# A change to a kernel

A Trainium2 kernel in Tile. Each change is traced through the code before it is run; then its result is given, and at the end why.

## The inputs

From the reference program:

~~~python
kernel_name = 'mk_decoder_preln_d2_seqx_r4_2c236e'
~~~

The reference program's inputs, by name, type and shape:

~~~text
x: float32 [2, 1024, 256]
ctx_768: float32 [2, 64, 192]
mask_BxS2_bk0: bool [2, 64]
L0_attn_ln1_g: float32 [256]
L0_attn_ln1_b: float32 [256]
L0_attn_wq: float32 [256, 256]
L0_attn_wk: float32 [256, 256]
L0_attn_wv: float32 [256, 256]
L0_attn_wo: float32 [256, 256]
L0_attn_bo: float32 [256]
L0_attn_ln2_g: float32 [256]
L0_attn_ln2_b: float32 [256]
L0_attn_w_ff1: float32 [256, 1024]
L0_attn_b_ff1: float32 [1024]
L0_attn_w_ff2: float32 [1024, 256]
L0_attn_b_ff2: float32 [256]
L0_attn_w_d: float32 [256, 256]
L0_attn_b_d: float32 [256]
L0_xattn_ln_x_g: float32 [192]
L0_xattn_ln_x_b: float32 [192]
L0_xattn_ln_l_g: float32 [256]
L0_xattn_ln_l_b: float32 [256]
L0_xattn_qn_g: float32 [64]
L0_xattn_kn_g: float32 [64]
L0_xattn_Wq: float32 [256, 256]
L0_xattn_Wkv: float32 [512, 192]
L0_xattn_Wlkv: float32 [512, 256]
L0_xattn_Wo: float32 [256, 256]
L0_xattn_bo: float32 [256]
L0_ffn_wf: float32 [256, 256]
L0_ffn_uf: float32 [256, 256]
L0_ffn_bf: float32 [256]
L0_ffn_wi: float32 [256, 256]
L0_ffn_ui: float32 [256, 256]
L0_ffn_bi: float32 [256]
L0_ffn_wc: float32 [256, 256]
L0_ffn_uc: float32 [256, 256]
L0_ffn_bc: float32 [256]
L0_ffn_wo: float32 [256, 256]
L0_ffn_uo: float32 [256, 256]
L0_ffn_bo: float32 [256]
L0_ffn_in_c: float32 [256]
L1_attn_Wqkv: float32 [16, 256, 48]
L1_attn_bqkv: float32 [16, 48]
L1_attn_Wout: float32 [256, 256]
L1_attn_bout: float32 [256]
L1_xattn_wq: float32 [256, 256]
L1_xattn_bq: float32 [256]
L1_xattn_wk: float32 [192, 256]
L1_xattn_bk: float32 [256]
L1_xattn_wv: float32 [192, 256]
L1_xattn_bv: float32 [256]
L1_xattn_wo: float32 [256, 256]
L1_xattn_bo: float32 [256]
L1_ffn_router_w: float32 [256, 8]
L1_ffn_w0_kernel: float32 [8, 256, 1368]
L1_ffn_w1_kernel: float32 [8, 256, 1368]
L1_ffn_wo_kernel: float32 [8, 1368, 256]
~~~

## The kernel

This version passes the check below. Parts that the changes do not touch are left out, as marked.

~~~python
from contextlib import ExitStack, contextmanager
from itertools import chain, zip_longest
import concourse.bass as bass
import concourse.tile as tile
from concourse import mybir
from concourse.masks import make_identity
from concourse._compat import with_exitstack
F32 = mybir.dt.float32
BF16 = mybir.dt.bfloat16
U8 = mybir.dt.uint8
AF = mybir.ActivationFunctionType
ALU = mybir.AluOpType
AX = mybir.AxisListType
P = 128
B, N, D = 2, 1024, 256
NT = B * N // P
TB = N // P
DC = D // P
CTX, CK, CP = 64, 192, 96
FF = 1024
EPS = 1e-5
NEG = -1e30
G, E, C, SG = 8, 8, 64, 256
HID = 1368
AWAY = 1024
# ... lines 26 to 38 left out
    plan, at = {}, 0
# ... lines 40 to 53 left out
        for name, (at, ch, cols) in plan.items()
    }
def drain(steps):
    for _ in steps:
        pass
class Core:
# ... lines 60 to 71 left out
    def t(self):
        return self.ps.tile([P, 512], F32, tag="t", bufs=self.count["t"], name="ps_t")
    def o(self):
        return self.ps.tile([P, 512], F32, tag="o", bufs=self.count["o"], name="ps_o")
    def small(self, shape, tag, bufs=4):
        return self.tiny.tile(shape, F32, tag=tag, bufs=bufs, name=tag)
    def evac(self, out, in_):
# ... lines 79 to 81 left out
        else:
            self.nc.scalar.copy(out, in_)
    def vec(self, name, i=0, parts=P):
        at = VEC[name][0] + i
        return self.vecs[:parts, at : at + 1]
    def affine(self, out, in_, scale, bias, kc):
        if kc % 2 == 0:
            self.nc.vector.tensor_scalar(out, in_, scale, bias, ALU.mult, ALU.add)
        else:
            self.nc.scalar.activation(out, in_, AF.Identity, bias=bias, scale=scale)
    def rsqrt(self, v, n, parts=P):
        nc = self.nc
        if n <= 8:
            y = self.small([P, n], f"rs_y{n}")
            nc.gpsimd.tensor_tensor(y[:parts], v, self.minus_half[:parts, :n], ALU.pow)
            return y
        sd = self.small([P, n], f"rs_sd{n}")
        y = self.small([P, n], f"rs_y{n}")
        t = self.small([P, n], f"rs_t{n}")
        nc.scalar.activation(sd[:parts], v, AF.Sqrt)
        nc.vector.reciprocal(y[:parts], sd[:parts])
        nc.vector.tensor_mul(t[:parts], y[:parts], y[:parts])
        nc.vector.tensor_mul(t[:parts], t[:parts], v)
        nc.vector.tensor_scalar(t[:parts], t[:parts], -0.5, 1.5, ALU.mult, ALU.add)
        nc.vector.tensor_mul(y[:parts], y[:parts], t[:parts])
        return y
    def ln_stats(self, rows, n, twice=False, parts=P):
        nc = self.nc
        st = self.small([P, n, 6], f"ln_st{n}")
        mv = self.small([P, n, 2], f"ln_mv{n}")
        for i in range(n):
            nc.vector.bn_stats(st[:parts, i, :], rows(i))
        for i in range(n):
            nc.vector.bn_aggr(mv[:parts, i, :], st[:parts, i, :])
        ve = self.small([P, n], f"ln_ve{n}")
        nc.vector.tensor_scalar_add(ve[:parts], mv[:parts, :, 1], EPS)
        r = self.rsqrt(ve[:parts], n, parts)
        if not twice:
            return mv, r
        u = self.small([P, n], f"ln_u{n}")
        nc.vector.tensor_mul(u[:parts], r[:parts], r[:parts])
        nc.vector.tensor_mul(u[:parts], u[:parts], mv[:parts, :, 1])
        nc.vector.tensor_scalar_add(u[:parts], u[:parts], EPS)
        r2 = self.rsqrt(u[:parts], n, parts)
        rr = self.small([P, n], f"ln_rr{n}")
        nc.vector.tensor_mul(rr[:parts], r2[:parts], r[:parts])
        return mv, r, rr
    def ln_apply(self, out, in_, mv, r, i):
        self.nc.vector.tensor_scalar(
            out, in_, mv[:, i, 0:1], r[:, i : i + 1], ALU.subtract, ALU.mult
        )
    def feature_major(self, rows, dst, put=None):
        for kc in range(DC):
            tb = self.t()
            for i in range(4):
                self.nc.tensor.transpose(tb[:, i * P : (i + 1) * P], rows(i)[:, kc * P : (kc + 1) * P], self.ident)
            if put is None:
                self.evac(dst[:, kc, :], tb)
            else:
                put(dst[:, kc, :], tb, kc)
# ... lines 142 to 144 left out
    def add_row(self, four, name):
        self.nc.gpsimd.tensor_tensor(four, four, self.row(name).unsqueeze(1).to_broadcast([P, 4, D]), ALU.add)
# ... lines 147 to 151 left out
def norm_rows(k, pool, x, g, twice=False, bufs=2):
    rows = lambda i: x[:, 4 * g + i, :]
    got = k.ln_stats(rows, 4, twice)
    r = got[-1]
    xh = pool.tile([P, 4, D], F32, tag="xh", bufs=bufs, name="xh")
    for i in range(4):
        k.ln_apply(xh[:, i, :], rows(i), got[0], r, i)
    return xh
class Linear:
# ... lines 161 to 170 left out
    def turned(self, rows, out, put):
        k = self.k
        for kc in range(DC):
            tb = k.t()
            for i in range(4):
                k.nc.tensor.transpose(tb[:, i * P : (i + 1) * P], rows[:, i, kc * P : (kc + 1) * P], k.ident)
            put(out[:, kc, :], tb, kc)
    def norm(self, b, half):
# ... lines 179 to 183 left out
        mv, r, rr = k.ln_stats(rows, 4, twice=True)
        xh = self.rows4("xh").rearrange("p (t d) -> p t d", d=D)
        for i in range(4):
            k.ln_apply(xh[:, i, :], rows(i), mv, rr, i)
        self.turned(
            xh, self.hT[b][:, :, half * 512 : (half + 1) * 512],
            lambda out, in_, kc: k.affine(out, in_, k.vec("ln1_g", kc), k.vec("ln1_b", kc), kc),
        )
        for i in range(4):
            k.ln_apply(self.h0[:, 4 * g + i, :], rows(i), mv, r, i)
    def keys(self, b):
        k, nc, w = self.k, self.k.nc, self.w
        scale = 64.0 ** -0.25
        hT = self.hT[b]
        kT = self.kT[b] = self.long("kT")
        for mc in range(DC):
# ... lines 200 to 209 left out
            m = k.small([P, 1], "k_m")
            nc.vector.tensor_reduce(m, s, AX.X, ALU.max, negate=True)
            nc.vector.tensor_scalar_mul(m, m, scale)
            nc.scalar.activation(
                kT[:, mc, :], s, AF.Exp, bias=m, scale=scale, accum_out=self.ksum[:, b, mc : mc + 1]
            )
        nc.vector.reciprocal(self.ksum[:, b, :], self.ksum[:, b, :])
# ... lines 217 to 230 left out
    def values(self, b):
        vr = self.vr[b] = self.own.tile([P, TB, D], F32, tag="vr", bufs=2, name="vr")
        for g in range(2):
            s = self.rows_of(b, g, "wv")
            self.k.nc.scalar.copy(vr[:, 4 * g : 4 * g + 4, :].rearrange("p t d -> p (t d)"), s)
    def queries(self, b):
        k, nc = self.k, self.k.nc
        scale = 64.0 ** -0.25
        qT = self.qT[b] = self.long("qT")
        for g in range(2):
# ... lines 241 to 243 left out
            m, sm = k.small([P, 16], "q_m"), k.small([P, 16], "q_s")
            nc.vector.tensor_reduce(m, s, AX.X, ALU.max)
            nc.vector.tensor_tensor(q3, s, m.unsqueeze(2).to_broadcast([P, 16, 64]), ALU.subtract)
            nc.scalar.activation(qe, qe, AF.Exp, scale=scale)
            nc.vector.tensor_reduce(sm, q3, AX.X, ALU.add)
            nc.vector.reciprocal(sm, sm)
            nc.vector.tensor_tensor(q3, q3, sm.unsqueeze(2).to_broadcast([P, 16, 64]), ALU.mult)
# ... lines 251 to 254 left out
    def context(self, b):
# ... lines 256 to 258 left out
        for at in range(0, TB, 4):
# ... lines 260 to 270 left out
        for pr in range(DC):
            for i in range(TB):
                nc.tensor.matmul(
                    t[:, pr * P : (pr + 1) * P],
                    lhsT=vr[:, i, pr * P : (pr + 1) * P],
                    rhs=krs[i // 4][:, i % 4, pr * P : (pr + 1) * P],
# ... lines 277 to 279 left out
        for hh in range(2):
            sl = slice(hh * 64, hh * 64 + 64)
            nc.vector.tensor_copy(c[sl, :, sl], t[sl, : DC * P].rearrange("p (r d) -> p r d", r=DC)[:, :, sl])
        t = k.t()
        for pr in range(DC):
            nc.tensor.matmul(
                t[:, pr * D : (pr + 1) * D], lhsT=c[:, pr, :], rhs=w["wo"][:, pr, :], start=True, stop=True
            )
        wc = self.wc[b] = self.own.tile([P, DC, D], F32, tag=f"wc{b}", bufs=1, name=f"wc{b}")
        sums = self.ksum[:, b, :]
        nc.vector.scalar_tensor_tensor(
            wc[:64, 0, :], t[:64, :D], sums[:64, 0:1], k.row("bo")[:64], ALU.mult, ALU.add
        )
        nc.vector.tensor_scalar_mul(wc[64:, 0, :], t[64:, :D], sums[64:, 0:1])
        nc.vector.tensor_scalar_mul(wc[:, 1, :], t[:, D:], sums[:, 1:2])
    def attend(self, b):
        k, nc = self.k, self.k.nc
        for g in range(2):
            s = k.s()
            for i in range(4):
                at = (4 * g + i) * P
                for pr in range(DC):
                    nc.tensor.matmul(
                        s[:, i * D : (i + 1) * D],
                        lhsT=self.qT[b][:, pr, at : at + P],
                        rhs=self.wc[b][:, pr, :],
                        start=(pr == 0),
                        stop=(pr == DC - 1),
# ... lines 308 to 310 left out
    def front(self, g):
# ... lines 312 to 314 left out
        mv, r = k.ln_stats(rows, 4)
        xh = self.four("xh").rearrange("p (t d) -> p t d", d=D)
        for i in range(4):
            k.ln_apply(xh[:, i, :], rows(i), mv, r, i)
        hT = self.ffT[g] = self.four("hT2").rearrange("p (c n) -> p c n", c=DC)
        self.turned(
            xh, hT, lambda out, in_, kc: k.affine(out, in_, k.vec("ln2_g", kc), k.vec("ln2_b", kc), kc)
        )
    def back(self, g):
# ... lines 324 to 337 left out
        for f2 in range(4):
            fT = self.pool.tile([P, 2, 512], F32, tag="fT", bufs=4, name="fT")
            for i in range(2):
                tb = k.t()
                fc = 2 * f2 + i
                for kc in range(DC):
                    nc.tensor.matmul(
                        tb,
# ... lines 346 to 350 left out
                nc.scalar.activation(fT[:, i, :], tb, AF.Gelu_apprx_tanh, bias=k.vec("b_ff1", fc))
# ... lines 352 to 365 left out
        oT = self.four("oT").rearrange("p (c n) -> p c n", c=DC)
        for dc in range(DC):
            nc.scalar.activation(
                oT[:, dc, :], out[:, dc * 512 : (dc + 1) * 512], AF.Identity, bias=k.vec("b_ff2", dc)
# ... lines 370 to 372 left out
        nc.vector.tensor_tensor(four, four, k.row("b_d").unsqueeze(1).to_broadcast([P, 4, D]), ALU.add)
        s = k.f()
        for i in range(4):
            for c in range(DC):
                nc.tensor.matmul(
                    s[:, i * D : (i + 1) * D],
                    lhsT=oT[:, c, i * P : (i + 1) * P],
# ... lines 380 to 385 left out
    def attention(self, own):
# ... lines 387 to 408 left out
        drain(self.back(0))
        self.attend(1)
    def rest(self):
        drain(self.back(1))
        for g in range(2, 4):
            self.front(g)
class Latent:
# ... lines 416 to 418 left out
    def __init__(self, k, x, wt, pool):
# ... lines 420 to 423 left out
        self.pair1 = tile("pair1", [P, P])
        self.pair1h = tile("pair1h", [P, P], BF16)
        self.ones_h = tile("ones_h", [P, P], BF16)
        self.ident_h = tile("ident_h", [P, P], BF16)
        nc.gpsimd.memset(self.pair1, 0.0)
        for hh in range(2):
            sl = slice(hh * 64, hh * 64 + 64)
            nc.gpsimd.memset(self.pair1[sl, sl], 1.0)
        nc.gpsimd.tensor_copy(self.pair1h, self.pair1)
        nc.gpsimd.memset(self.ones_h, 1.0)
        nc.gpsimd.tensor_copy(self.ident_h, k.ident)
        self.parts = []
        for i in range(2):
# ... lines 437 to 447 stand in the diff
        cr = tile("cr", [P, CK])
        nc.sync.dma_start(out=cr, in_=ctx)
        m8 = tile("m8", [P, B * CTX], U8)
        nc.sync.dma_start(out=m8, in_=mask[0].partition_broadcast(P))
        self.mrow = tile("mrow", [P, B, CTX])
        nc.vector.tensor_copy(self.mrow.rearrange("p b n -> p (b n)"), m8)
        nc.vector.tensor_scalar(self.mrow, self.mrow, 1.0, -NEG, ALU.subtract, ALU.mult)
        c8 = tile("c8", [P, B], U8)
        for hh in range(2):
            for b in range(B):
                nc.sync.dma_start(
                    out=c8[hh * 64 : hh * 64 + 64, b : b + 1],
# ... lines 460 to 463 left out
        nc.vector.tensor_scalar(self.mcol, self.mcol, 1.0, -NEG, ALU.subtract, ALU.mult)
# ... lines 465 to 468 left out
        mv, r = k.ln_stats(lambda i: cr, 1)
        nc.vector.tensor_scalar(cr, cr, mv[:, 0, 0:1], r[:, 0:1], ALU.subtract, ALU.mult)
        yield
        tb = k.t()
        for kc in range(2):
            nc.tensor.transpose(tb[:CP, kc * P : (kc + 1) * P], cr[:, kc * CP : (kc + 1) * CP], k.ident)
        xcT = tile("xcT", [CP, 2, B, 2, CTX])
        for kc in range(2):
            for d in range(2):
                k.affine(
                    xcT[:, kc, :, d, :],
                    tb[:CP, kc * P : (kc + 1) * P].rearrange("p (b n) -> p b n", b=B),
# ... lines 481 to 483 left out
        for b in range(B):
            tb = k.t()
            for kc in range(2):
                nc.tensor.matmul(
                    tb,
# ... lines 489 to 494 left out
            sq = pool.tile([P, D], F32, tag="cksq", bufs=2, name="cksq")
            nc.scalar.copy(kt, tb[:, :D])
            for hh in range(2):
                sl = slice(hh * 64, hh * 64 + 64)
                nc.vector.tensor_copy(
                    self.vbd[sl, b, :, hh, :],
                    tb[sl, D:].rearrange("p (r h d) -> p r h d", h=2, d=64)[:, :, hh, :],
                )
            yield
            nc.vector.tensor_mul(sq, kt, kt)
            ss = k.small([P, 4], "ss4")
            nc.vector.tensor_reduce(ss, sq.rearrange("p (h d) -> p h d", d=64), AX.X, ALU.add)
            nc.vector.tensor_scalar(ss, ss, 1.0 / 64, 1e-16, ALU.mult, ALU.max)
            ri = k.rsqrt(ss, 4)
            k3 = kt.rearrange("p (h d) -> p h d", d=64)
            nc.vector.tensor_tensor(k3, k3, ri.unsqueeze(2).to_broadcast([P, 4, 64]), ALU.mult)
            tb = k.t()
            for pr in range(2):
                nc.tensor.transpose(tb[:, pr * P : (pr + 1) * P], kt[:, pr * P : (pr + 1) * P], k.ident)
            for hh in range(2):
                sl = slice(hh * 64, hh * 64 + 64)
                nc.vector.tensor_scalar_mul(
                    self.kbd[sl, b, :, hh, :],
                    tb[sl, : 2 * P].rearrange("p (r d n) -> p r d n", r=2, d=2)[:, :, hh, :],
                    self.gk[sl],
                )
            yield
# ... lines 522 to 529 stand in the diff
                for i in range(4):
                    at = (kc * 4 + i) * P
                    nc.tensor.transpose(s[:, at : at + P], xh[:, i, kc * P : (kc + 1) * P], k.ident)
            for kc in range(DC):
                k.affine(
# ... lines 535 to 543 stand in the diff
                for kc in range(DC):
                    nc.tensor.matmul(
                        s[:, i * 512 : (i + 1) * 512],
                        lhsT=lnT[:, kc, (t + i) * P : (t + i + 1) * P],
                        rhs=w["qk"][:, kc, :],
                        start=(kc == 0),
                        stop=(kc == DC - 1),
                    )
# ... lines 552 to 559 stand in the diff
        vr = self.vr[b] = keep.tile([P, TB, D], F32, tag="vr", bufs=1, name="vr")
        for t in range(0, TB, 4):
            s = k.s()
            for i in range(4):
                for kc in range(DC):
                    nc.tensor.matmul(
                        s[:, i * D : (i + 1) * D],
                        lhsT=lnT[:, kc, (t + i) * P : (t + i + 1) * P],
                        rhs=w["v"][:, kc, :],
                        start=(kc == 0),
                        stop=(kc == DC - 1),
# ... lines 571 to 578 stand in the diff
                q3, q3, ri[:, t * 8 : (t + 4) * 8].unsqueeze(2).to_broadcast([P, 32, 64]), ALU.mult
            )
            yield
        for pr in range(2):
            u = 2 * b + pr
            for tiles, name, at, g in ((self.q, "qT", 0, self.gq), (self.kt, "kT", D, self.gk)):
                dst = tiles[u] = keep.tile([P, N], F32, tag=name, bufs=2, name=name)
                s = k.s()
                for t in range(TB):
                    nc.tensor.transpose(
                        s[:, t * P : (t + 1) * P], qk[:, t, at + pr * P : at + (pr + 1) * P], k.ident
                    )
                nc.scalar.activation(dst, s, AF.Copy, scale=g)
                if pr:
# ... lines 593 to 595 left out
    def maxima(self, u):
        k, nc, pool = self.k, self.k.nc, self.late
        b, pr = divmod(u, 2)
        q, kt = self.q[u], self.kt[u]
        part = pool.tile([P, 3, TB, 2], F32, tag="part", bufs=2, name="part")
        for j in range(2):
            s = k.s()
            for i in range(4):
                nc.tensor.matmul(
                    s[:, i * P : (i + 1) * P],
                    lhsT=q[:, (4 * j + i) * P : (4 * j + i + 1) * P],
                    rhs=self.kbd[:, b, pr].rearrange("p h n -> p (h n)"),
                    start=(i == 0),
                    stop=(i == 3),
                    skip_group_check=True,
                )
            s3 = s[:, :512].rearrange("p (g n) -> p g n", n=CTX)
            nc.vector.tensor_tensor(
                s3, s3, self.mrow[:, b].unsqueeze(1).to_broadcast([P, 8, CTX]), ALU.add
            )
            nc.vector.tensor_reduce(
                part[:, 2, 4 * j : 4 * j + 4, :].rearrange("p t h -> p (t h)"), s3, AX.X, ALU.max, negate=True
            )
            yield
        for qt in range(TB):
            for half in range(2):
                s = k.s()
                s3 = s.rearrange("p (h n) -> p h n", h=2)
                for hh in range(2):
                    rows = slice(hh * 64, hh * 64 + 64)
# ... lines 626 to 632 left out
                nc.vector.tensor_reduce(part[:, half, qt, :], s3, AX.X, ALU.max, negate=True)
                yield
        m = pool.tile([P, TB, 2], F32, tag="m", bufs=2, name="m")
        nc.vector.tensor_tensor(m, part[:, 0], part[:, 1], ALU.min)
        nc.vector.tensor_tensor(m, m, part[:, 2], ALU.min)
# ... lines 638 to 642 left out
    def augment(self, u):
        k, nc, pool = self.k, self.k.nc, self.late
        tb = k.t().bitcast(BF16)
        mp = self.parts[u % 2].rearrange("p t h c -> p t (h c)")
        for t in range(TB):
            nc.tensor.transpose(tb[:, t * P : (t + 1) * P], mp[:, t, :], self.ident_h)
        rows = self.rows[u] = pool.tile([P, N], BF16, tag="mrows", bufs=2, name="mrows")
        nc.vector.tensor_copy(rows, tb)
    def product(self):
        k, nc, pool = self.k, self.k.nc, self.late
        u, j, kk, first, last, pT, acc = self.waiting.pop(0)
        b, pr = divmod(u, 2)
        if first:
            self.o = k.o()
        if kk < TB:
            for hh in range(2):
                h = 2 * pr + hh
                nc.tensor.matmul(
                    self.o[hh * 64 : hh * 64 + 64, :],
                    lhsT=self.vr[b][:, kk, h * 64 : (h + 1) * 64],
                    rhs=pT[:, hh, :],
                    start=first,
                    stop=last,
                    skip_group_check=True,
                )
        else:
            nc.tensor.matmul(
                self.o, lhsT=self.vbd[:, b, pr].rearrange("p h d -> p (h d)"), rhs=pT[:, 0, :],
                start=first, stop=last, skip_group_check=True,
            )
            self.text_pT = pT
# ... lines 674 to 690 stand in the diff
        q, kt, rows = self.q[u], self.kt[u], self.rows[u]
        for j in range(2):
            cols = slice(j * 512, (j + 1) * 512)
            acc = pool.tile([P, 2, 512], F32, tag="acc", bufs=2, name="acc")
            for n, kk in enumerate([TB] + list(range(TB))):
                s = k.s()
                pT = pool.tile([P, 2, 512], F32, tag="pT", bufs=5, name="pT")
                if kk == TB:
                    nc.tensor.matmul(
                        s[:, :512], lhsT=self.kbd[:, b, pr].rearrange("p h n -> p (h n)"), rhs=q[:, cols],
                        start=True, stop=False,
                    )
                    nc.tensor.matmul(s[:, :512], lhsT=self.pair1h, rhs=rows[:, cols], start=False, stop=True)
                    nc.scalar.activation(pT[:, 0, :], s[:, :512], AF.Exp, bias=self.mcol[:, b : b + 1])
                else:
                    s3 = s.rearrange("p (h n) -> p h n", h=2)
                    for i in range(2):
                        for hh in range(2):
                            hr = slice(hh * 64, hh * 64 + 64)
                            nc.tensor.matmul(
                                s3[:, hh, :],
                                lhsT=self.ones_h[hr, :] if i else kt[hr, kk * P : (kk + 1) * P],
                                rhs=rows[hr, cols] if i else q[hr, cols],
                                start=(i == 0),
                                stop=(i == 1),
                            )
                    nc.scalar.activation(pT, s3, AF.Exp)
                    if n == 1:
                        before = pT
# ... lines 720 to 725 stand in the diff
                yield
    def finish(self, b):
        k, nc, x = self.k, self.k.nc, self.x
        for j in range(2):
            s = k.s()
            for i in range(4):
                for c in range(DC):
                    nc.tensor.matmul(
                        s[:, i * D : (i + 1) * D],
                        lhsT=self.oT[(b, j)][:, c, i * P : (i + 1) * P],
                        rhs=self.w["wo"][:, c, :],
                        start=(c == 0),
                        stop=(c == DC - 1),
                    )
            four = x[:, b * TB + 4 * j : b * TB + 4 * j + 4, :]
            nc.vector.tensor_tensor(four, four, s.rearrange("p (t d) -> p t d", t=4), ALU.add)
            yield
    def start(self, ctx, mask):
        text, prepare = self.text(ctx, mask), self.prepare(0)
        next(text)
# ... lines 746 to 748 left out
    def run(self, late):
        def drain(steps):
            for _ in steps:
                pass
        self.late, self.oT = late, {}
# ... lines 754 to 756 left out
        def max_step():
# ... lines 758 to 763 left out
            next(ahead)
            made += 1
            if i == n - 1:
                drain(ahead)
# ... lines 768 to 775 left out
        for u in range(units):
# ... lines 777 to 779 left out
            for i in range(n):
                if u == 2 and i == 4:
                    side = self.finish(0)
                if u != 0 or i < n - self.LEAD:
                    max_step()
                next(attend)
                next(side, None)
                if u + 1 < units and i == n - self.LEAD + 2:
                    self.augment(u + 1)
            drain(attend)
            if u == 0:
                drain(side)
                for _ in range(self.LEAD):
                    max_step()
# ... lines 794 to 800 stand in the diff
    xT = pool.tile([P, DC, B * N], F32, tag="xT", bufs=1, name="xT")
    for g in range(NT // 4):
        xh = norm_rows(k, pool, x, g)
        k.feature_major(lambda i: xh[:, i, :], xT[:, :, g * 512 : (g + 1) * 512])
    gb = pool.tile([P, 3, DC], F32, tag="gb", bufs=1, name="gb")
    for gi, (u, bias) in enumerate((("uf", "bf"), ("ui", "bi"), ("uc", "bc"))):
        for mc in range(DC):
            o = k.t()
            for kc in range(DC):
                nc.tensor.matmul(
                    o[:, 0:1],
                    lhsT=w[u][:, kc, mc * P : (mc + 1) * P],
# ... lines 813 to 816 left out
            nc.vector.tensor_add(gb[:, gi, mc : mc + 1], o[:, 0:1], k.vec(bias, mc))
    state = None
    for step in range(2):
        new = pool.tile([P, DC, N], F32, tag="state", bufs=2, name="state")
        for nb in range(2):
            cols = slice(nb * 512, (nb + 1) * 512)
            for mc in range(DC):
                gates = []
                for gi, (wn, un, bias) in enumerate((("wf", "uf", "bf"), ("wi", "ui", "bi"), ("wc", "uc", "bc"))):
# ... lines 826 to 838 left out
                    nc.scalar.activation(
                        gt, o, AF.Tanh if gi == 2 else AF.Sigmoid,
                        bias=k.vec(bias, mc) if step else gb[:, gi, mc : mc + 1],
# ... lines 842 to 849 left out
                else:
                    nc.vector.scalar_tensor_tensor(
                        new[:, mc, cols], f, k.vec("in_c", mc), i, ALU.mult, ALU.add
# ... lines 853 to 856 left out
        for t in range(NT):
            rows = slice((t % TB) * P, (t % TB + 1) * P)
# ... lines 859 to 870 left out
class Causal:
# ... lines 872 to 880 left out
        at = VEC["sq_b"][0]
# ... lines 882 to 892 left out
    def prepare(self, b):
# ... lines 894 to 898 left out
        for g in range(2):
            xh = norm_rows(k, pool, x, 2 * b + g, bufs=1)
# ... lines 901 to 903 left out
            for kc in range(DC):
                for i in range(4):
                    at = (kc * 4 + i) * P
                    nc.tensor.transpose(s[:, at : at + P], xh[:, i, kc * P : (kc + 1) * P], k.ident)
            nc.scalar.copy(xT[:, :, g * 512 : (g + 1) * 512], s.rearrange("p (c n) -> p c n", c=DC))
            yield
        for t in range(0, TB, 4):
# ... lines 911 to 920 left out
            nc.vector.tensor_tensor(
                vr[:, t : t + 4, :, :16],
                s.rearrange("p (t h d) -> p t h d", t=4, d=16),
                self.bv.rearrange("p (h d) -> p h d", d=16).unsqueeze(1).to_broadcast([P, 4, 16, 16]),
                ALU.add,
            )
            yield
    def project(self, u):
        k, nc, pool = self.k, self.k.nc, self.pool
        b, grp = divmod(u, 4)
        for name, tiles, bias, scale in (
            ("k", self.kt, k.vec("sk_b", grp), 1.0),
            ("q", self.q, self.qb[:, grp : grp + 1], 0.25),
        ):
# ... lines 935 to 945 left out
            nc.scalar.activation(dst, s, AF.Identity, bias=bias, scale=scale)
            yield
    def plan(self):
        b = []
        for j in range(2):
            for kk in list(range(4 * j, 4 * j + 4)) + list(range(4 * j)):
                b += [(j, kk, pr, max(0, kk * P - j * 512)) for pr in (1, 0)]
        left = [(qt, half, pr) for qt in range(TB) for half in range(qt // 4 + 1) for pr in range(2)]
        wide = lambda qt, half: min(512, (qt + 1) * P - half * 512)
        a = [None] * len(b)
        for i, (_, _, pr, q0) in enumerate(b):
            at = (i + self.LEAD) % len(b)
            pick = next(
                e for e in left if wide(*e[:2]) == 512 - q0 and e[2] != pr and (e[0] < 4) == (at < 8)
# ... lines 960 to 963 left out
    def maxima(self, u):
        k, nc, pool = self.k, self.k.nc, self.pool
        q, kt, m = self.q[u], self.kt[u], self.mneg[u % 2]
        part = pool.tile([P, 2, 4, 4], F32, tag="part", bufs=2, name="part")
        for qt, half, pr, n in self.a:
# ... lines 969 to 971 left out
            for hh in range(2):
                rows = slice((2 * pr + hh) * 32, (2 * pr + hh) * 32 + 32)
# ... lines 974 to 980 left out
            if at + n == (qt + 1) * P:
                nc.vector.tensor_tensor(
                    s3[:, :, n - P : n],
                    s3[:, :, n - P : n],
                    k.causal.unsqueeze(1).to_broadcast([P, 2, P]),
                    ALU.add,
                )
            two = slice(2 * pr, 2 * pr + 2)
            out = m[:, qt, two, AUG] if qt < 4 else part[:, half, qt - 4, two]
            nc.vector.tensor_reduce(out, s3[:, :, :n], AX.X, ALU.max, negate=True)
            yield
        nc.vector.tensor_tensor(m[:, 4:, :, AUG], part[:, 0], part[:, 1], ALU.min)
    def augment(self, u, half):
# ... lines 994 to 999 left out
        nc.vector.tensor_tensor(q, q, s[:, :512], ALU.add)
    def product(self):
# ... lines 1002 to 1006 left out
        cols = slice(q0, 512) if first else slice(mid, 512) if self.half else slice(q0, mid)
        for hh in range(4):
            nc.tensor.matmul(
# ... lines 1010 to 1014 left out
                skip_group_check=True,
# ... lines 1016 to 1020 left out
        if last:
            nc.scalar.copy(oS[:, grp, j * 512 : (j + 1) * 512], self.o)
    def attend(self, u):
# ... lines 1024 to 1029 left out
        for j, kk, pr, q0 in self.b:
            if pr:
                pts = {}
            pT = pts[pr] = self.late.tile([P, 2, 512], F32, tag="pT", bufs=7, name="pT")
            heads = []
            for hh in range(2):
                rows = slice((2 * pr + hh) * 32, (2 * pr + hh) * 32 + 32)
# ... lines 1037 to 1047 left out
            if kk >= 4 * j:
                nc.gpsimd.affine_select(
                    out=pT[:, :, q0 : q0 + P], in_=pT[:, :, q0 : q0 + P], compare_op=ALU.is_ge,
                    fill=0.0, base=0, pattern=[[0, 2], [1, P]], channel_multiplier=-1,
# ... lines 1052 to 1054 left out
            if pr == 0:
# ... lines 1056 to 1058 left out
    def finish(self, b):
        k, nc, pool, x = self.k, self.k.nc, self.pool, self.x
        oS = self.oS[b]
        for t in range(0, TB, 2):
            s = k.s()
            for i in range(2):
                for grp in range(4):
                    at = i * 512 + grp * P
                    nc.tensor.transpose(s[:, at : at + P], oS[:, grp, (t + i) * P : (t + i + 1) * P], k.ident)
            s3 = s.rearrange("p (t h d) -> p t h d", t=2, d=32)
            rd = k.small([P, 2, 16], "rd")
            nc.vector.reciprocal(rd, s3[:, :, :, AUG])
            y = self.late.tile([P, 2, D], F32, tag="y", bufs=1, name="y")
            nc.vector.tensor_tensor(
                y.rearrange("p t (h d) -> p t h d", d=16),
                s3[:, :, :, :16],
                rd.unsqueeze(3).to_broadcast([P, 2, 16, 16]),
                ALU.mult,
            )
            yield
            s = k.s()
            for c in range(DC):
                for i in range(2):
                    at = (c * 2 + i) * P
                    nc.tensor.transpose(s[:, at : at + P], y[:, i, c * P : (c + 1) * P], k.ident)
            yT = self.late.tile([P, DC, 2 * P], F32, tag="yT", bufs=2, name="yT")
            nc.scalar.copy(yT.rearrange("p c n -> p (c n)"), s[:, :512])
            yield
            for i in range(2):
                for c in range(DC):
                    nc.tensor.matmul(
                        s[:, 512 + i * D : 512 + (i + 1) * D],
                        lhsT=yT[:, c, i * P : (i + 1) * P],
                        rhs=self.w["wo"][:, c, :],
                        start=(c == 0),
                        stop=(c == DC - 1),
                    )
            two = x[:, b * TB + t : b * TB + t + 2, :]
            nc.vector.tensor_tensor(two, two, s[:, 512:].rearrange("p (t d) -> p t d", t=2), ALU.add)
            yield
# ... lines 1099 to 1101 left out
    def run(self, late):
        self.late = late
        def drain(steps):
            for _ in steps:
                pass
# ... lines 1107 to 1109 left out
        def max_step():
# ... lines 1111 to 1116 left out
            next(ahead)
            made += 1
            if i == n - 1:
                drain(ahead)
# ... lines 1121 to 1124 left out
        for u in range(units):
# ... lines 1126 to 1129 left out
            for i in range(n):
                if u == 4 and i == 4:
                    side = self.finish(0)
# ... lines 1133 to 1135 left out
                next(attend)
                if i in (10, 14):
                    next(project, None)
                if i % 3 == 2:
                    next(side, None)
# ... lines 1141 to 1144 left out
            drain(attend)
            drain(project)
            if u <= 1:
                drain(side)
        while self.waiting:
            self.product()
        drain(side)
        drain(self.finish(1))
class Cross:
    def __init__(self, k, x, wt, pool):
# ... lines 1155 to 1160 left out
        for base, step, mult in ((0, -16, 1), (15, 16, -1)):
            nc.gpsimd.affine_select(
                out=self.own, in_=self.own, compare_op=ALU.is_ge, fill=0.0, base=base,
                pattern=[[step, 8], [0, CTX]], channel_multiplier=mult,
# ... lines 1165 to 1169 left out
        self.to_heads = tile("to_heads", [P, 8, 32])
        nc.gpsimd.memset(self.to_heads, 0.0)
        flat = self.to_heads.rearrange("p j n -> p (j n)")
        for hh in range(2):
            for at in (hh, hh + 16):
                nc.gpsimd.memset(flat[hh * 64 : hh * 64 + 64, at : at + 239 : 34], 1.0)
        self.to_rows = tile("to_rows", [P, DC, 8, 16])
        nc.gpsimd.memset(self.to_rows, 1.0)
        for q in range(4):
            part = self.to_rows[q * 32 : q * 32 + 32]
            for sign in (1, -1):
                nc.gpsimd.affine_select(
                    out=part, in_=part, compare_op=ALU.is_ge, fill=0.0, base=0,
                    pattern=[[-8 * sign, DC], [-sign, 8], [0, 16]], channel_multiplier=sign,
                )
        self.parts = []
        for hh in range(2):
# ... lines 1187 to 1190 left out
        at = VEC["xq_b"][0]
        nc.vector.tensor_scalar_mul(self.qb, k.vecs[:, at : at + 2], 0.25)
        self.q, self.xh = {}, {}
    def text(self, ctxT):
# ... lines 1195 to 1209 left out
        for b in range(B):
# ... lines 1211 to 1228 left out
            for c in range(DC):
                nc.vector.scalar_tensor_tensor(
                    self.keys[:, b, c],
                    s[:, c * CTX : (c + 1) * CTX].unsqueeze(1).to_broadcast([P, 8, CTX]),
                    k.vec("xk_b", c), self.own, ALU.add, ALU.mult,
                )
            for hh in range(2):
                rows = slice(hh * 64, hh * 64 + 64)
                of = lambda t: t.rearrange("p (c g h d) -> p c g h d", c=DC, h=2, d=16)[:, :, :, hh, :]
                nc.vector.tensor_tensor(
                    self.values[rows, b, :, :, hh, :], of(s[rows, 512 : 512 + D]), of(bv[rows]), ALU.add
                )
            yield
    def norm(self, u):
        k, nc, pool = self.k, self.k.nc, self.pool
        four = self.x[:, 4 * u : 4 * u + 4, :]
        st = k.small([P, 4, 6], "st", 2)
        mv = k.small([P, 4, 2], "mv", 2)
        ve = k.small([P, 4], "ve", 2)
        for i in range(4):
            nc.vector.bn_stats(st[:, i, :], four[:, i, :])
            if i % 2:
                yield
        for i in range(4):
            nc.vector.bn_aggr(mv[:, i, :], st[:, i, :])
        nc.vector.tensor_scalar_add(ve, mv[:, :, 1], EPS)
        r = k.rsqrt(ve, 4)
        yield
        xh = self.xh[u] = pool.tile([P, 4, D], F32, tag="xh", bufs=2, name="xh")
        for i in range(4):
            k.ln_apply(xh[:, i, :], four[:, i, :], mv, r, i)
# ... lines 1260 to 1263 left out
    def front(self, u):
        k, nc, pool = self.k, self.k.nc, self.pool
        b = u // 2
        xh = self.xh.pop(u)
        s = k.s()
        for kc in range(DC):
            for i in range(4):
                at = (kc * 4 + i) * P
                nc.tensor.transpose(s[:, at : at + P], xh[:, i, kc * P : (kc + 1) * P], k.ident)
        xT = pool.tile([P, DC, 512], F32, tag="xT", bufs=2, name="xT")
        nc.scalar.copy(xT, s.rearrange("p (c n) -> p c n", c=DC))
# ... lines 1275 to 1286 left out
        nc.vector.tensor_scalar(q[:, 0, :], s[:, :512], k.vec("xq_b", 0), 0.25, ALU.add, ALU.mult)
        nc.scalar.activation(q[:, 1, :], s[:, 512:], AF.Identity, bias=self.qb[:, 1:2], scale=0.25)
        yield
        m = pool.tile([P, 4, 16], F32, tag="m", bufs=2, name="m")
        for i in range(4):
# ... lines 1292 to 1300 left out
            nc.vector.tensor_reduce(
                m[:, i, :], s.rearrange("p (h n) -> p h n", n=CTX), AX.X, ALU.max, negate=True
            )
            if i == 3:
                mp = self.parts[u % 2]
                for part in range(3):
                    nc.vector.tensor_copy(mp[:, :, :, part], m)
                    if part < 2:
                        nc.vector.tensor_tensor(m, m, mp[:, :, :, part], ALU.subtract)
            yield
    def back(self, u):
# ... lines 1312 to 1314 left out
        tb = k.t().bitcast(BF16)
        mp = self.parts[u % 2].rearrange("p t h d -> p t (h d)")
        for c in range(DC):
            for i in range(4):
                at = (c * 4 + i) * P
                nc.tensor.transpose(tb[:, at : at + P], mp[:, i, c * P : (c + 1) * P], self.ident_h)
        rows = pool.tile([P, DC, 512], BF16, tag="mrows", bufs=2, name="mrows")
        nc.vector.tensor_copy(rows.rearrange("p c n -> p (c n)"), tb)
        yield
        pTs = []
        for c in range(DC):
            pair = [k.s(), k.s()]
            for i in range(2):
                for g in range(4):
                    gr = slice(g * 32, g * 32 + 32)
# ... lines 1330 to 1342 left out
        s, sums = k.s(), k.t()
# ... lines 1344 to 1353 left out
        nc.scalar.copy(os.rearrange("p c n -> p (c n)"), s)
        yield
        for c in range(DC):
            for g in range(4):
                for t in range(4):
                    nc.tensor.matmul(
                        sums[t * 32 : t * 32 + 32, :P],
                        lhsT=self.to_heads[:, 4 * c + g, :],
# ... lines 1362 to 1365 left out
        rs = pool.tile([P, P], F32, tag="rs", bufs=2, name="rs")
        nc.vector.reciprocal(rs, sums[:, :P])
# ... lines 1368 to 1370 left out
        for c in range(DC):
            for t in range(4):
                tr = slice(t * 32, t * 32 + 32)
                at = t % 2 * 512 + c * P
                nc.tensor.matmul(
                    pair[t // 2][:, at : at + P],
                    lhsT=self.to_rows[tr, c].rearrange("p h d -> p (h d)"),
                    rhs=rs[tr, :],
# ... lines 1379 to 1381 left out
        for i in range(2):
            of = lambda v: v[:, :, i * D : (i + 1) * D].rearrange("p c (t n) -> p c t n", n=P)
            nc.vector.tensor_tensor(
                of(yT), of(os), pair[i].rearrange("p (t m n) -> p m t n", t=2, n=P)[:, :DC], ALU.mult
# ... lines 1386 to 1398 left out
        nc.vector.tensor_tensor(four, four, s.rearrange("p (t d) -> p t d", t=4), ALU.add)
        yield
    def run(self, ctxT, moe):
        def drain(steps):
            for _ in steps:
                pass
# ... lines 1405 to 1408 left out
        next(text)
        drain(self.norm(0))
        drain(text)
        front = self.front(0)
        next(front)
        next(front)
        drain(self.norm(1))
        drain(front)
        before = iter(())
        for u in range(units):
# ... lines 1419 to 1422 left out
            for step in order if u else order.replace("r", ""):
                next({"b": back, "f": front, "n": norm, "o": before, "r": route, "c": choose}[step], None)
            for steps in (front, norm):
                drain(steps)
            before = back
        drain(before)
        drain(route)
        drain(choose)
# ... lines 1431 to 1434 left out
class Experts:
    def __init__(self, k, pool, x, xn, w0, w1, wo, router):
# ... lines 1437 to 1445 left out
        self.rank, self.base = tile("rank", [P, TB, E]), tile("base", [P, TB, E])
        nc.gpsimd.iota(self.rank, pattern=[[0, TB], [-1, E]], base=E, channel_multiplier=0,
                       allow_small_or_imprecise_dtypes=True)
        nc.gpsimd.iota(self.base, pattern=[[0, TB], [C, E]], base=AWAY, channel_multiplier=0,
                       allow_small_or_imprecise_dtypes=True)
        self.iota = [tile(f"iota{i}", [P, E * C]) for i in range(2)]
        nc.gpsimd.iota(self.iota[0], pattern=[[1, E * C]], base=AWAY, channel_multiplier=0,
                       allow_small_or_imprecise_dtypes=True)
        nc.gpsimd.iota(self.iota[1].rearrange("p (q h c) -> p q h c", h=2, c=C),
                       pattern=[[2 * C, E // 2], [-C, 2], [1, C]], base=AWAY + C, channel_multiplier=0,
# ... lines 1456 to 1476 left out
    def scores(self, u, pool):
        k, nc = self.k, self.k.nc
        four = self.x[:, 4 * u : 4 * u + 4, :]
        st = pool.tile([P, 4, 6], F32, tag="r_st", bufs=1, name="r_st")
        mv = pool.tile([P, 4, 2], F32, tag="r_mv", bufs=1, name="r_mv")
        ve = pool.tile([P, 4], F32, tag="r_ve", bufs=1, name="r_ve")
        for i in range(4):
            nc.vector.bn_stats(st[:, i, :], four[:, i, :])
            if i == 1:
                yield
        for i in range(4):
            nc.vector.bn_aggr(mv[:, i, :], st[:, i, :])
        nc.vector.tensor_scalar_add(ve, mv[:, :, 1], EPS)
        yield
        r = k.rsqrt(ve, 4)
        yield
        for i in range(4):
            k.ln_apply(self.xn[:, 4 * u + i, :], four[:, i, :], mv, r, i)
# ... lines 1495 to 1501 left out
        nc.scalar.copy(xT, s.rearrange("p (c n) -> p c n", c=DC))
# ... lines 1503 to 1513 left out
        nc.scalar.copy(self.lg[:, 4 * u : 4 * u + 4, :].rearrange("p t e -> p (t e)"), t[:, : 4 * E])
        yield
    def choose(self, b, pool):
        k, nc = self.k, self.k.nc
        mine = slice(b * TB, (b + 1) * TB)
# ... lines 1519 to 1522 left out
        bc = lambda v: v.unsqueeze(2).to_broadcast([P, TB, E])
        d, e, tmp, m1, m2 = r("d"), r("e"), r("tmp"), r("m1"), r("m2")
        mx, sm = r1("mx"), r1("sm")
        nc.vector.tensor_reduce(mx, lg, AX.X, ALU.max)
        nc.vector.tensor_tensor(d, lg, bc(mx), ALU.subtract)
        nc.scalar.activation(e, d, AF.Exp)
        nc.vector.scalar_tensor_tensor(tmp, d, 0.0, self.rank, ALU.is_equal, ALU.mult)
        nc.vector.tensor_reduce(sm, tmp, AX.X, ALU.max)
# ... lines 1531 to 1533 left out
        def before(mask):
            tb = k.t()
            out = tb[:, : TB * E].rearrange("p (g h e) -> p h g e", h=2, e=E)
            nc.tensor.matmul(out[:, 0], lhsT=k.strict, rhs=flat(mask)[:, 0], start=True, stop=True)
            nc.tensor.matmul(out[:, 1], lhsT=k.strict, rhs=flat(mask)[:, 1], start=True, stop=False)
            nc.tensor.matmul(out[:, 1], lhsT=k.ones, rhs=flat(mask)[:, 0], start=False, stop=True)
            return tb, tb[:, : TB * E].rearrange("p (t e) -> p t e", e=E)
        tb, out1 = before(m1)
        tot = tb[:, TB * E : TB * E + 4 * E].rearrange("p (g e) -> p g e", e=E)
        nc.tensor.matmul(tot, lhsT=k.ones, rhs=flat(m1)[:, 0], start=True, stop=False)
        nc.tensor.matmul(tot, lhsT=k.ones, rhs=flat(m1)[:, 1], start=False, stop=True)
        rest = d
        nc.vector.scalar_tensor_tensor(rest, m1, 0.0, e, ALU.is_equal, ALU.mult)
        nc.vector.tensor_reduce(gates[1], rest, AX.X, ALU.max)
        nc.vector.tensor_tensor(tmp, rest, bc(gates[1]), ALU.is_equal)
        nc.vector.tensor_mul(tmp, tmp, self.rank)
        nc.vector.tensor_reduce(sm, tmp, AX.X, ALU.max)
# ... lines 1551 to 1554 left out
        def place(out, m, slot):
            nc.vector.scalar_tensor_tensor(m, out, float(C), m, ALU.is_lt, ALU.mult)
# ... lines 1557 to 1577 left out
    def combine(self, cp, cT, t):
# ... lines 1579 to 1586 left out
        tb = k.t()
# ... lines 1588 to 1593 left out
    def run_in(self, pool, out, held):
# ... lines 1595 to 1623 left out
        with tc.tile_pool(name="moe_hid", bufs=1) as hp:
            for e in range(E):
# ... lines 1626 to 1644 left out
                for sp in range(2):
                    o = k.o()
                    for i in range(2):
                        st = 2 * sp + i
# ... lines 1649 to 1684 left out
def decoder_kernel(ctx: ExitStack, tc: tile.TileContext, a, out):
    nc = tc.nc
    const = ctx.enter_context(tc.tile_pool(name="const", bufs=1))
# ... lines 1688 to 1698 left out
    k.ones = const.tile([P, P], F32, tag="ones", name="ones")
    nc.gpsimd.memset(k.ones, 1.0)
    k.ones_row = k.ones[0:1, :]
    k.minus_half = const.tile([P, 8], F32, tag="minus_half", name="minus_half")
# ... lines 1703 to 1782 left out
    for name, (at, ch, cols) in plan.items():
# ... lines 1784 to 1794 left out
def _arrays(i):
    import numpy as np
    i = {n: np.asarray(v) for n, v in i.items()}
    A, X, R, S, Y, M = "L0_attn_", "L0_xattn_", "L0_ffn_", "L1_attn_", "L1_xattn_", "L1_ffn_"
    wqkv = i[S + "Wqkv"].transpose(1, 0, 2)
    bqkv = i[S + "bqkv"]
    sq, sk, sv = (wqkv[:, :, n * 16 : n * 16 + 16].reshape(D, D) for n in range(3))
# ... lines 1802 to 1811 left out
    for n, (at, cols) in VEC.items():
        v = vec[n].reshape(cols, -1).T
        vecs[: v.shape[0], at : at + cols] = v
    row = {
        "bo": i[A + "bo"], "b_d": i[A + "b_d"], "xa_bo": i[X + "bo"],
        "cell_bo": i[R + "bo"], "bout": i[S + "bout"], "xb_bo": i[Y + "bo"], "sv_b": bv, "xv_b": i[Y + "bv"],
    }
# ... lines 1819 to 1859 left out
~~~

## The check

Each version is built for the chip and then run in the instruction-level simulator with its race detector on. The run must end, and the outputs must be finite and agree with the reference within bounds. A version can fail by a data race, a semaphore race, a deadlock, NaN or inf, wrong values, a read of memory that it has not written, or a refusal by the build. The simulator fills memory that was never written with NaN and refuses most reads of bytes that still belong to an earlier tile. Tile gives a tile its slot at its first write; tiles of one tag take their slots in the order in which the code first writes them, while other ready work may be reordered; a deadlock over slots is found when the kernel is built. The race detector takes semaphore waits and drains, with what follows from them, as order. Queue order serves between TensorE's matmuls and transposes, except in the row-tile case below; on another engine it does not order a compute instruction's write after an earlier compute instruction's read, whatever the distance. It also counts as data races, when nothing orders them, two engines on one PSUM bank and 32-partition quadrant, reads included; two matmuls from different row tiles of one tiling mode into one bank and quadrant; and two Pool instructions in which different Q7 cores both read or both write the same 16 partitions, the cores being counted from each operand's start partition. A wait on an engine's compute instruction covers its earlier compute instructions. Most reads of SBUF or PSUM bytes last written under another tensor's name are refused, padding included.

## Change 1, to the kernel above

~~~diff
--- before.py
+++ after.py
@@ -437,11 +437,22 @@
             m = tile(f"mparts{i}", [P, TB, 2, 64], BF16)
             nc.gpsimd.memset(m, 0.0)
             self.parts.append(m)
+        self.to_heads = tile("to_heads", [P, 48])
+        nc.gpsimd.memset(self.to_heads, 0.0)
+        nc.gpsimd.memset(self.to_heads[:, 16:32], 1.0)
+        self.to_rows = tile("to_rows", [P, 4, 2, 64])
+        nc.gpsimd.memset(self.to_rows, 1.0)
+        for sign in (1, -1):
+            nc.gpsimd.affine_select(
+                out=self.to_rows, in_=self.to_rows, compare_op=ALU.is_ge, fill=0.0, base=0,
+                pattern=[[-32 * sign, 4], [-16 * sign, 2], [0, 64]], channel_multiplier=sign,
+            )
         self.gk = k.vec("kn_g")
         self.gq = tile("gq", [P, 1])
         nc.vector.tensor_scalar_mul(self.gq, k.vec("qn_g"), 0.125)
         self.q, self.kt, self.vr, self.rows = {}, {}, {}, {}
         self.waiting = []
+        self.undivided = None
     def text(self, ctx, mask):
         k, nc, pool, w = self.k, self.k.nc, self.pool, self.w
         tile = lambda name, shape, dt=F32: pool.tile(shape, dt, tag=name, bufs=1, name=name)
@@ -522,8 +533,31 @@
     def prepare(self, b):
         k, nc, pool, x, w = self.k, self.k.nc, self.pool, self.x, self.w
         lnT = pool.tile([P, DC, N], F32, tag="lnT", bufs=1, name="lnT")
+        st, mv = k.small([P, TB, 6], "pr_st", 1), k.small([P, TB, 2], "pr_mv", 1)
+        u, rr, nm = (k.small([P, TB], f"pr_{n}", 1) for n in ("u", "rr", "nm"))
+        for i in range(TB):
+            nc.vector.bn_stats(st[:, i, :], x[:, 8 * b + i, :])
+            if i == 3:
+                yield
+        for i in range(TB):
+            nc.vector.bn_aggr(mv[:, i, :], st[:, i, :])
+        nc.vector.tensor_scalar_add(u, mv[:, :, 1], EPS)
+        r = k.rsqrt(u, TB)
+        yield
+        nc.vector.tensor_mul(u, r, r)
+        nc.vector.tensor_mul(u, u, mv[:, :, 1])
+        nc.vector.tensor_scalar_add(u, u, EPS)
+        r2 = k.rsqrt(u, TB)
+        yield
+        nc.vector.tensor_mul(rr, r2, r)
+        nc.vector.scalar_tensor_tensor(nm, mv[:, :, 0], -1.0, rr, ALU.mult, ALU.mult)
         for g in range(2):
-            xh = norm_rows(k, pool, x, 2 * b + g, twice=True, bufs=1)
+            xh = pool.tile([P, 4, D], F32, tag="xh", bufs=1, name="xh")
+            for i in range(4):
+                j = 4 * g + i
+                nc.scalar.activation(
+                    xh[:, i, :], x[:, 8 * b + j, :], AF.Identity, bias=nm[:, j : j + 1], scale=rr[:, j : j + 1]
+                )
             yield
             s = k.s()
             for kc in range(DC):
@@ -535,9 +569,10 @@
                     lnT[:, kc, g * 512 : (g + 1) * 512], s[:, kc * 512 : (kc + 1) * 512],
                     k.vec("ln_l_g", kc), k.vec("ln_l_b", kc), kc,
                 )
-            yield
+        yield
         qk = pool.tile([P, TB, 512], F32, tag="qk", bufs=1, name="qk")
-        ss = pool.tile([P, TB * 8], F32, tag="ss", bufs=2, name="ss")
+        ss = pool.tile([P, TB * 8], F32, tag="ss", bufs=1, name="ss")
+        ri = pool.tile([P, TB * 8], F32, tag="ri", bufs=1, name="ri")
         for t in range(0, TB, 2):
             s = k.s()
             for i in range(2):
@@ -552,8 +587,11 @@
             sq = pool.tile([P, 1024], F32, tag="sq", bufs=1, name="sq")
             nc.scalar.activation(sq, s, AF.Square)
             nc.scalar.copy(qk[:, t : t + 2, :].rearrange("p t n -> p (t n)"), s)
-            nc.vector.tensor_reduce(
-                ss[:, t * 8 : (t + 2) * 8], sq.rearrange("p (h d) -> p h d", d=64), AX.X, ALU.add
+            two = ss[:, t * 8 : (t + 2) * 8]
+            nc.vector.tensor_reduce(two, sq.rearrange("p (h d) -> p h d", d=64), AX.X, ALU.add)
+            nc.vector.tensor_scalar(two, two, 1.0 / 64, 1e-16, ALU.mult, ALU.max)
+            nc.gpsimd.tensor_tensor(
+                ri[:, t * 8 : (t + 2) * 8], two, k.minus_half[:, 0:1].to_broadcast([P, 16]), ALU.pow
             )
             yield
         keep = self.late if b else pool
@@ -571,8 +609,6 @@
                     )
             nc.scalar.copy(vr[:, t : t + 4, :].rearrange("p t d -> p (t d)"), s)
             yield
-        nc.vector.tensor_scalar(ss, ss, 1.0 / 64, 1e-16, ALU.mult, ALU.max)
-        ri = k.rsqrt(ss, TB * 8)
         for t in range(0, TB, 4):
             q3 = qk[:, t : t + 4, :].rearrange("p t (h d) -> p (t h) d", d=64)
             nc.vector.tensor_tensor(
@@ -674,17 +710,34 @@
         if not last:
             return
         sums = k.t()
-        nc.tensor.matmul(sums, lhsT=self.pair1, rhs=self.text_pT[:, 0, :], start=True, stop=False, skip_group_check=True)
-        for hh in range(2):
-            nc.tensor.matmul(
-                sums[hh * 64 : hh * 64 + 64, :], lhsT=k.ones[:, :64], rhs=acc[:, hh, :],
-                start=False, stop=True, skip_group_check=True,
-            )
+        for i in range(3):
+            lhsT = (self.pair1[:, 48:80], self.to_heads[:, 16:48], self.to_heads[:, 0:32])[i]
+            rhs = (self.text_pT[:, 0, :], acc[:, 0, :], acc[:, 1, :])[i]
+            for t in range(4):
+                nc.tensor.matmul(
+                    sums[t * 32 : t * 32 + 32, :P], lhsT=lhsT, rhs=rhs[:, t * P : (t + 1) * P],
+                    start=(i == 0), stop=(i == 2),
+                )
         if pr == 0:
             self.oT[(b, j)] = pool.tile([P, 2, 512], F32, tag=f"oT{j}", bufs=1, name=f"oT{j}")
-        rs = pool.tile([P, 512], F32, tag="rs", bufs=2, name="rs")
-        nc.vector.reciprocal(rs, sums)
-        nc.vector.tensor_tensor(self.oT[(b, j)][:, pr, :], self.o, rs, ALU.mult)
+        out = self.oT[(b, j)][:, pr, :]
+        nc.scalar.copy(out, self.o)
+        rs = pool.tile([P, P], F32, tag="rs", bufs=2, name="rs")
+        nc.vector.reciprocal(rs, sums[:, :P])
+        self.undivided = (out, rs)
+    def divide(self):
+        if self.undivided is None:
+            return
+        k, nc = self.k, self.k.nc
+        out, rs = self.undivided
+        self.undivided = None
+        tb = k.t()
+        for t in range(4):
+            nc.tensor.matmul(
+                tb[:, t * P : (t + 1) * P], lhsT=self.to_rows[:, t].rearrange("p h d -> p (h d)"), rhs=rs,
+                start=True, stop=True,
+            )
+        nc.vector.tensor_tensor(out, out, tb, ALU.mult)
     def attend(self, u):
         k, nc, pool = self.k, self.k.nc, self.late
         b, pr = divmod(u, 2)
@@ -720,6 +773,7 @@
                     else:
                         add = nc.gpsimd if n % 2 else nc.vector
                         add.tensor_tensor(acc, before if n == 2 else acc, pT, ALU.add)
+                self.divide()
                 self.waiting.append((u, j, kk, n == 0, n == TB, pT, acc))
                 if len(self.waiting) > self.LAG:
                     self.product()
@@ -794,7 +848,10 @@
         while self.waiting:
             self.product()
         drain(side)
-        drain(self.finish(1))
+        finish = self.finish(1)
+        next(finish)
+        self.divide()
+        drain(finish)
 def recurrent_cell(k, x, wt, pool):
     nc = k.nc
     w = views(wt, W_CELL)
~~~

### Trace

1. The hunks, in order.
- `__init__`: new SBUF tiles `to_heads` [128, 48] and `to_rows` [128, 4, 2, 64], built on GpSimd; `self.undivided`.
- `prepare`, norm: statistics for eight row tiles at once, small tags `pr_*` (bufs 1), `rs_y8` from two `rsqrt` calls; `xh` now written on ScalarE; three added yields.
- `prepare`: the yield after the `lnT` affine leaves the `g` loop; `ss` to bufs 1; new tile `ri`.
- The scale and clamp move into the `t` loop, 16 columns a trip, where a GpSimd `pow` is added; the later `rsqrt(ss, 64)` goes.
- `product`: sums into `sums[t*32 : t*32+32, :128]` (tag `t`), ScalarE copy of `self.o` to `oT`, `rs` shrinks to [128, 128]; new `divide` with a second `k.t()`.
- `attend` calls `divide` each step; `run` splits `finish(1)` around a last `divide`.

2. Constants. `to_heads` is 1 in columns 16..31. So `to_heads[:, 16:48]` is 1 in its columns 0..15, and `to_heads[:, 0:32]` in its columns 16..31. `pair1[:, 48:80]`: columns 48..63 are 1 on partitions 0..63, columns 64..79 on partitions 64..127. The select form at `Cross.to_rows` keeps where multiplier·p + pattern ≥ 0. Sign 1 keeps p − 32t − 16h ≥ 0, sign −1 keeps the reverse, so `to_rows[p, t, h, :]` is 1 only at p = 32t + 16h. All operands start at partition 0 and span 128, so each Q7 core stays on its own 16 partitions. Both tiles are fully memset before any read.

3. Norm values. `u = var + EPS`, `r = u^-0.5`, `u = r·r·var + EPS`, `rr = r2·r`: the same chain as `ln_stats(twice=True)`. `nm = -mean·rr`, and the activation gives `x·rr + nm = (x − mean)·rr`. Rows: old `4*(2b+g)+i`, new `8*b + 4*g + i`, equal; b = 1, g = 1, i = 3 gives row 15 of NT = 16. `rsqrt` with n = 8 takes the GpSimd branch and reads `minus_half[:, :8]`, exactly its width. Do `r` and `r2` fit? Tag `rs_y8` has 4 slots and two are live. `u` is overwritten after GpSimd reads it; same tile, so Tile places the wait.

4. `ri`. Trips t = 0, 2, 4, 6 write columns 0:16, 16:32, 32:48, 48:64. The readers take `ri[:, t*8:(t+4)*8]` for t = 0, 4: 0:32 and 32:64, all written earlier in the generator. The `pow` has SBUF operands only, legal for GpSimd; the exponent is a zero-step read of column 0. The Trainium skill does not say whether GpSimd takes that step; `add_row` uses a zero step on a middle dim only, so this stays a small open build risk. With bufs 1, `prepare(1)` writes `ss`, `ri` and `pr_*` after all readers in `prepare(0)`, provided that generator has ended; the driving lines 746 to 748 are left out.

5. Sums. For column tile t the output is partitions 32t..32t+31, one quadrant, start 0/32/64/96. i = 0 has `start=True`; by the Trainium skill, "PSUM — Partial Sum Buffer", such a matmul clears bits only on the quadrants it writes, so the four groups stay independent. All use 128 contraction rows, one row tile. Row 32t+0..15 collects text keys of head 0 plus `acc[:, 0]`; rows 32t+16..31 head 1 plus `acc[:, 1]`; column n is query 128t + n. Every element of `sums[:, :P]` is written and positive, so `rs` is finite. `skip_group_check` is gone; groups differ in quadrant, and the group check is not printed.

6. `divide` values. `tb[h*64+d, t*128+n] = rs[32t+16h, n]`, the reciprocal for head h, query 128t + n, matching the layout of `self.o`. Four `start=True, stop=True` matmuls share the bank on disjoint columns; nothing accumulates and the data stays. All 512 columns are written before the multiply, which has one PSUM input. `self.o` is now read by ScalarE alone, and `rs` has 2 slots with one live inside `attend`. Tag `t`: `sums` is released by the reciprocal before `tb` needs a slot.

7. Is every `undivided` consumed inside `attend`? Each step runs `divide`, appends, then at most one `product`. Last products lie nine steps apart, so a pending pair is divided on the next step. Does `finish(0)` see divided data? It is created at u = 2, i = 4, and its first `next(side)` follows `next(attend)` at i = 4, j = 0 reading `oT[(0,0)]`; j = 1 is read at i = 5. The last product of (u=1, j=1) is popped at step LAG − 1 of u = 2 and divided at step LAG, which needs LAG ≤ 5. `LAG` is left out; tag `pT` with `bufs=5` holds LAG + 1 waiting tiles, so LAG ≤ 4. `text_pT` also stays live until the last product of its group. The divide precedes the read.

8. The tail. After u = 3 the queue holds LAG entries, all of (u=3, j=1) as LAG < 9. The last product of (3, 0) was popped at step 8 + LAG ≤ 12 and divided by step 13 of 18. `while self.waiting` then sets `undivided` once, for `oT[(1,1)][:, 1, :]`. `next(finish)` runs j = 0, reading only `oT[(1,0)]`, fully divided. `self.divide()` follows, then `drain(finish)` runs j = 1 on `oT[(1,1)]`. Each j has its own `k.s()`, and `divide` uses tag `t`. The order holds.

9. `oT` slots, bufs 1. `oT0` for b = 1 is first written at the last product of (2, 0), step 8 + LAG, after `finish(0)` read it at step 4. `oT1` likewise later. No cycle forms.

10. Yield counts. Before `keep = self.late if b else pool`: old 4 + 4 = 8 yields, new 3 + 2 + 1 + 4 = 10. `prepare(1)` gains two yields in total. As `side` at u = 0 it gets one `next` a step and `drain(side)` ends it, so the printed lines tolerate the shift. `start` interleaves `text` and `prepare(0)` in lines 746 to 748, left out; the two share no printed data tile. The removed yield lay between `k.s()` uses that are each consumed before the next allocation.

11. Space. Added per partition: `to_rows` 2048 B, `to_heads` 192 B, `ri` 256 B, `pr_*` about 350 B, `rs_y8` 4 × 32 B. Removed, among others: `rs` 2 × 1536 B, one `ss` slot, and the `rs_*64` tags, 3 × 4 × 256 B. Growth is about 2 KiB in one pool at worst; the total cannot be formed.

12. Weighing. No printed line yields a certain fault. The open items are the broadcast exponent on GpSimd, the dropped `skip_group_check`, and 2 KiB of SBUF. The riskiest new access is the read of `oT[(1,1)]` in the tail, closed by `self.divide()` standing between `next(finish)` and `drain(finish)`. The forecast is a pass.

Verdict before the run: it passes the check (chance of passing: 77 in 100).

### Result

The version passed the check.

## Why change 1 passed

A near version failed with a data race:

~~~text
PsumBankConflict: PSUM bank conflict (core 0): PE WRITE(ps_t_1774) and the earlier PE WRITE(ps_t_1774) both use PSUM bank 6, partitions 0-31, and nothing orders them: the earlier instruction is PE instruction #786 and engine PE is only synchronized with PE instructions through #769. PSUM collision: two Tensor Engine matmuls from different row tiles (stationary operands at SBUF partitions 0 and 32, tiling mode 32x128) write the same PSUM bank quadrant (partitions 0-127 and 0-127) without ordering. The PE array runs different row tiles of one tiling mode concurrently; on trn2 this is NRT error 1004 (PSUM_COLLISION) at 4 or more fp32 columns per matmul and silently wrong sums at 1-2 columns.
[cut]
~~~

From that version to this one:

~~~diff
--- before.py
+++ after.py
@@ -441,13 +441,11 @@
         nc.gpsimd.memset(self.to_heads, 0.0)
         nc.gpsimd.memset(self.to_heads[:, 16:32], 1.0)
-        self.to_rows = tile("to_rows", [P, 2, 64])
+        self.to_rows = tile("to_rows", [P, 4, 2, 64])
         nc.gpsimd.memset(self.to_rows, 1.0)
-        for q in range(4):
-            part = self.to_rows[q * 32 : q * 32 + 32]
-            for sign in (1, -1):
-                nc.gpsimd.affine_select(
-                    out=part, in_=part, compare_op=ALU.is_ge, fill=0.0, base=0,
-                    pattern=[[-16 * sign, 2], [0, 64]], channel_multiplier=sign,
-                )
+        for sign in (1, -1):
+            nc.gpsimd.affine_select(
+                out=self.to_rows, in_=self.to_rows, compare_op=ALU.is_ge, fill=0.0, base=0,
+                pattern=[[-32 * sign, 4], [-16 * sign, 2], [0, 64]], channel_multiplier=sign,
+            )
         self.gk = k.vec("kn_g")
         self.gq = tile("gq", [P, 1])
@@ -736,8 +734,6 @@
         tb = k.t()
         for t in range(4):
-            tr = slice(t * 32, t * 32 + 32)
             nc.tensor.matmul(
-                tb[:, t * P : (t + 1) * P],
-                lhsT=self.to_rows[tr].rearrange("p h d -> p (h d)"), rhs=rs[tr, :],
+                tb[:, t * P : (t + 1) * P], lhsT=self.to_rows[:, t].rearrange("p h d -> p (h d)"), rhs=rs,
                 start=True, stop=True,
             )
~~~

The tightest place is `divide`, where four matmuls write one `k.t()` tile, 512 fp32 columns, which is one bank, each over partitions 0 to 127. The deciding rule is in the Trainium skill, "PSUM — Partial Sum Buffer": matmuls from different row tiles of one tiling mode must not write one bank and quadrant unsynchronised. The message states the same rule with the same thresholds.

The near version sliced `lhsT=self.to_rows[tr]` and `rhs=rs[tr, :]` with 32 rows each, starting at partitions 0, 32, 64 and 96. The message names stationary operands at partitions 0 and 32, mode 32x128, and a `ps_t` tile written on partitions 0-127. Its printed part gives no source line, so the pair is likely trips t = 0 and 1. At 128 columns each, the chip result would be error 1004 (not run).

This version uses `lhsT=self.to_rows[:, t]` and `rhs=rs`, so all four contract over 128 partitions in one row tile and queue order serves. The selection moved into the data: `[-32 * sign, 4]` leaves a 1 only at partition 32t + 16h.

`Cross.back` keeps 32-row slices, protected by `pair[t // 2]` and `at = t % 2 * 512 + c * P`, which give each t its own bank.

The trace in hindsight. Steps 2, 5, 6 and 8 carried the forecast. Step 6 passed the shared bank in `divide` on "disjoint columns" and never tested row tiles; the row-tile check appears in step 5, for `sums` alone. Step 12 therefore ranked the tail read of `oT[(1,1)]` as riskiest and missed the access the near version broke. The pass settles, for the build and simulator, the broadcast exponent on GpSimd, the dropped `skip_group_check` and the added SBUF. Step 7 inferred `LAG` from `bufs=5`, and step 8 used that bound; steps 4 and 10 rested on left-out driver lines; step 11 formed no total.

To carry over. When a change adds several matmuls into one PSUM bank, check the start partition and row count of each `lhsT`: 32-row slices at different starts are different row tiles and, in one tiling mode with nothing ordering them, collide in a shared quadrant even on disjoint columns. Separate banks, or full 128-row operands with a zero-filled selector, avoid this.
